# A change to a kernel

A Trainium2 kernel in raw Bass. Each change is traced through the code before it is run; then its result is given, and at the end why.

## The inputs

From the reference program:

~~~python
kernel_name = 'mk_recurrent_d2_jaxref_r8_1ca995'
~~~

The reference program's inputs, by name, type and shape:

~~~text
L0_attn_x: float32 [16, 256, 128]
L0_attn_W: float32 [128, 128]
L0_attn_b: float32 [128]
L0_ffn_shared_gate: float32 [256, 128]
L0_ffn_shared_up: float32 [256, 128]
L0_ffn_shared_down: float32 [128, 256]
L0_ffn_gate_w: float32 [8, 128, 256]
L0_ffn_up_w: float32 [8, 128, 256]
L0_ffn_down_w: float32 [8, 256, 128]
L0_ffn_router_w: float32 [8, 128]
L0_ffn_routing_bias: float32 [8]
L1_attn_Wqkv: float32 [128, 128]
L1_attn_temp: float32 [16, 1]
L1_attn_Wout: float32 [128, 128]
L1_attn_bout: float32 [128]
L1_ffn_Wp1: float32 [128, 128]
L1_ffn_bp1: float32 [128]
L1_ffn_Wp2: float32 [128, 8]
L1_ffn_bp2: float32 [8]
L1_ffn_W1: float32 [8, 128, 256]
L1_ffn_b1: float32 [8, 256]
L1_ffn_W2: float32 [8, 256, 128]
L1_ffn_b2: float32 [8, 128]
L1_ffn_Wo: float32 [128, 128]
L1_ffn_bo: float32 [128]
~~~

## The kernel

This version passes the check below. Parts that the changes do not touch are left out, as marked.

~~~python
from contextlib import ExitStack
import numpy as np
import concourse.bass as bass
from concourse import mybir
F32 = mybir.dt.float32
BF16 = mybir.dt.bfloat16
I32 = mybir.dt.int32
U32 = mybir.dt.uint32
ALU = mybir.AluOpType
ACT = mybir.ActivationFunctionType
AX = mybir.AxisListType.X
NB = 16
NT = 32
NE = 8
NU = 71
NG = 18
ROW = 130
NOWHERE = 1 << 20
EPS = 1e-5
CW, _c = {}, 0
for _n, _w in [("ident", 128), ("dist", 512), ("upper", 128), ("e8", 256), ("unit", 72), ("head", 16)]:
    CW[_n] = (_c, _c + _w)
    _c += _w
CK = _c
# ... lines 25 to 28 left out
AK = _c
# ... lines 30 to 34 left out
DK = _c
EK = 516
class Line:
    def __init__(self, sem):
        self.sem, self.count, self.steps, self.past = sem, 0, [], {}
    def wait(self, *toks):
        for t in toks:
            if t is None:
                continue
            if isinstance(t, list):
                self.wait(*t)
                continue
            sem, v = t
            if self.past.get(sem.name, 0) < v:
                self.past[sem.name] = v
                self.steps.append(lambda e, s=sem, n=v: e.wait_ge(s, n))
    def do(self, fn, *toks):
        self.wait(*toks)
        self.steps.append(fn)
    def tell(self, fn, *toks):
        self.wait(*toks)
        self.count += 1
        self.steps.append(lambda e, f=fn: f(e).then_inc(self.sem, 1))
        return (self.sem, self.count)
    def dma(self, fn, box, *toks):
        self.wait(*toks)
        box[1] += 16
        self.steps.append(lambda e, f=fn, s=box[0]: f(e).then_inc(s, 16))
        return (box[0], box[1])
    def run(self, e):
        for s in self.steps:
            s(e)
def mm(out, lhsT, rhs, start=True, stop=True):
    return lambda e: e.matmul(out, lhsT, rhs, start=start, stop=stop)
def tr(out, in_, ident):
    return lambda e: e.transpose(out, in_, ident)
def act(out, in_, func, bias=0.0, scale=1.0, accum=None):
    if accum is None:
        return lambda e: e.activation(out, in_, func, bias=bias, scale=scale)
    return lambda e: e.activation(out, in_, func, bias=bias, scale=scale, accum_out=accum)
def cp(out, in_):
    return lambda e: e.tensor_copy(out, in_)
def tt(out, a, b, op):
    return lambda e: e.tensor_tensor(out, a, b, op)
def ts(out, a, s1, s2=None, op0=ALU.mult, op1=None):
    if op1 is None:
        return lambda e: e.tensor_scalar(out, a, s1, None, op0)
    return lambda e: e.tensor_scalar(out, a, s1, s2, op0, op1)
def stt(out, a, s, b, op0, op1):
    return lambda e: e.scalar_tensor_tensor(out=out, in0=a, scalar=s, in1=b, op0=op0, op1=op1)
def ttr(out, a, b, op0, op1, init, accum):
    return lambda e: e.tensor_tensor_reduce(out, a, b, 1.0, init, op0, op1, accum)
def red(out, a, op, negate=False):
    if negate:
        return lambda e: e.tensor_reduce(out, a, AX, op, negate=True)
    return lambda e: e.tensor_reduce(out, a, AX, op)
def rcp(out, a):
    return lambda e: e.reciprocal(out, a)
def scan(out, a, b):
    return lambda e: e.tensor_tensor_scan(out, a, b, 0.0, ALU.mult, ALU.add)
def bc(ap, shape):
    return ap.unsqueeze(len(shape) - 1).broadcast_to(shape)
def program(nc, D, out):
    with ExitStack() as ctx:
        def sb(name, shape, dt=F32):
            return ctx.enter_context(nc.sbuf_tensor(name, shape, dt))
        def sem(name):
            return ctx.enter_context(nc.semaphore(name))
        X = sb("X", [128, NT, 128])
        XA = sb("XA", [128, NT, ROW])
        XB = sb("XB", [128, NT, ROW])
        XT = sb("XT", [128, NT * 128])
        FT = sb("FT", [128, NT * 128])
        F = sb("F", [128, NT, 128])
        S = sb("S", [128, NT, 128])
        SH = sb("SH", [128, NT, 128])
        C = sb("C", [128, CK])
        WA = sb("WA", [128, AK])
        WB = sb("WB", [128, 768])
        WE = sb("WE", [128, NE * 768])
        WD = sb("WD", [128, DK])
        DI = sb("DI", [128, 64], I32)
        E = sb("E", [128, 2, 2, 256])
        PR = sb("PR", [128, 2, 2, 256])
        PT = sb("PT", [128, 2, 2, 256])
        ST = sb("ST", [128, NT, 6])
        MV = sb("MV", [128, NT, 2])
        RS = sb("RS", [128, NT])
        NM = sb("NM", [128, NT])
        SU = sb("SU", [128, NT])
        EPSB = sb("EPSB", [128, 1])
        BFC = sb("BFC", [128, 3, 256], BF16)
        RW = sb("RW", [128, 12, 32])
        POS = sb("POS", [128, 2, NT], I32)
        NI = sb("NI", [128, 2, 8], I32)
        EU = sb("EU", [128, 72])
        EUI = sb("EUI", [128, 72], I32)
        ONE = sb("ONE", [128, 256])
        ZB = sb("ZB", [128, ROW])
        XS = sb("XS", [128, 4, 4, ROW])
        XG = sb("XG", [128, 2, 512])
        HT = sb("HT", [128, 3, 256])
        YS = sb("YS", [128, 8, 128])
        SG = FT[:, 0:1536].rearrange("p (a b) -> p a b", a=3)
        HH = FT[:, 1536:3072].rearrange("p (a b) -> p a b", a=3)
# ... lines 140 to 143 left out
        WS = xs_flat[:, 0:4 * EK].rearrange("p (a b) -> p a b", a=4)
        UC = xg_flat[:, 0:504].rearrange("p (u e) -> p u e", e=7)
        JK = xg_flat.rearrange("p (a b) -> p a b", a=4)
        PXP = YS[:, :, :].rearrange("p (a b) d -> p a b d", a=2)
        WE2 = WE[:, 0:4096]
        YC = XB_flat[:, 0:8 * 512].rearrange("p (b q d) -> p b q d", b=8, q=4)
        OT = WE[:, 4096:5120].rearrange("p (a b) -> p a b", a=2)
        LG = WE[:, 5120:5632].rearrange("p (c i h) -> p c i h", c=8, i=4)
        HB = WE[:, 5632:5888].rearrange("p (b h) -> p b h", h=16)
        MX = WE[:, 5888:5952].rearrange("p (c m) -> p c m", c=8)
        SM = sb("SM", [128, 8, 32])
        A1 = sb("A1", [128, 16])
        SEL = sb("SEL", [16, 6, 8])
        SELI = sb("SELI", [16, 8], U32)
        BO3 = sb("BO3", [128, 128])
        PS = [ctx.enter_context(nc.psum_tensor(f"PS{i}", [128, 512], F32)) for i in range(8)]
        xs = nc.dram_tensor("xs_scratch", [NG * 4 * 128, ROW], F32, kind="Internal").ap()
        yc = nc.dram_tensor("yc_scratch", [NB * 128 * 4, 128], F32, kind="Internal").ap()
        def c_(n):
            return C[:, CW[n][0]:CW[n][1]]
        def a_(n):
            return WA[:, AW[n][0]:AW[n][1]]
        def d_(n):
            return WD[:, DW[n][0]:DW[n][1]]
        ident = c_("ident")
        pe, dve, sc, po, sp = (Line(sem(n)) for n in ("pe", "dve", "act", "pool", "sp"))
        box = {}
        def dsem(name):
            if name not in box:
                box[name] = [sem("d_" + name), 0]
            return box[name]
        def load(dst, src, name, *toks):
            return sp.dma(lambda e: e.dma_start(dst, src), dsem(name), *toks)
        def tile(T, t, n=1):
            return T[:, t * 128:(t + n) * 128]
        free = [None] * 8
        x_in = []
        def load_x(c):
            for b in (2 * c, 2 * c + 1):
                tok = load(X[:, 2 * b:2 * b + 2, :].rearrange("p i d -> p (i d)"),
                           D["x"][b].rearrange("(p i) d -> p (i d)", i=2), f"x{c}")
            x_in.append(tok)
        load_x(0)
        l_id = load(C[:, 0:128], D["consts"][:, 0:128], "id")
        l_wa = load(WA[:, :], D["wa"], "wa")
        load_x(1)
        for c in range(2, 8):
            load_x(c)
        l_c = load(C[:, 128:CK], D["consts"][:, 128:CK], "c")
        l_di = load(DI[:, :], D["dest"], "di")
        z1 = po.tell(lambda e: e.memset(ZB[:, :], 0.0))
        z2 = po.tell(lambda e: e.memset(ZB[:, 128:129].bitcast(I32), NOWHERE), z1)
        l_fill = load(xs.rearrange("(u p) r -> p u r", p=128), ZB[:, :].unsqueeze(1).broadcast_to([128, NG * 4, ROW]),
                      "fill", z2, x_in)
        l_wb = load(WB[:, :], D["wb"], "wb")
        l_we = load(WE[:, :], D["we"], "we")
        l_wd = load(WD[:, :], D["wd"], "wd")
        k_eps = po.tell(lambda e: e.memset(EPSB[:, :], EPS))
        k_one = po.tell(lambda e: e.memset(ONE[:, :], 1.0))
        k_bf1 = po.tell(lambda e: e.memset(BFC[:, 1, :], 1.0))
        def stats(T, t0, n, *toks):
            def one(t):
                return lambda e: e.bn_stats(ST[:, t, :], T[:, t, :])
            def two_(t):
                return lambda e: e.bn_aggr(MV[:, t, :], ST[:, t, :])
            a = [dve.tell(one(t), *toks) for t in range(t0, t0 + n)]
            return [dve.tell(two_(t), a[t - t0]) for t in range(t0, t0 + n)][-1]
        xt_done, xa_done, xb_done, sd_done = [], [], [], []
        def spread_in(c):
            t0 = 4 * c
            mv = stats(X, t0, 4, x_in[c])
            sd_done.append(sc.tell(act(RS[:, t0:t0 + 4], MV[:, t0:t0 + 4, 1], ACT.Sqrt, bias=EPSB[:, :]), mv, k_eps))
        def norm_in(c):
            t0 = 4 * c
            rs = dve.tell(rcp(RS[:, t0:t0 + 4], RS[:, t0:t0 + 4]), sd_done[c])
            for t in range(t0, t0 + 4):
                xa = dve.tell(ts(XA[:, t, 0:128], X[:, t, :], MV[:, t, 0:1], RS[:, t:t + 1], ALU.subtract, ALU.mult), rs)
            xa_done.append(xa)
        def turn_in(c):
            k = c % 2
            for j in range(4):
                tok = pe.tell(tr(PS[k][:, j * 128:(j + 1) * 128], XA[:, 4 * c + j, 0:128], ident), xa_done[c], l_id, free[k])
            free[k] = sc.tell(act(tile(XT, 4 * c, 4), PS[k][:, :], ACT.Copy), tok)
            xt_done.append(free[k])
        ft_done, f_done = [], []
        def logits(c):
            for t in range(4 * c, 4 * c + 4):
                tok = pe.tell(mm(PS[2][:, 8 * t:8 * t + 8], tile(XT, t), a_("router")), xt_done[c], l_wa)
            return tok
        def project(c):
            k = 3 + c % 2
            ft = pe.tell(mm(PS[k][:, :], a_("w0"), tile(XT, 4 * c, 4)), free[k])
            free[k] = sc.tell(act(tile(FT, 4 * c, 4), PS[k][:, :], ACT.Identity, bias=a_("b0")), ft, l_wa)
            ft_done.append(free[k])
        def turn_f(c):
            k = 5 + c % 2
            for j in range(4):
                tok = pe.tell(tr(PS[k][:, j * 128:(j + 1) * 128], tile(FT, 4 * c + j), ident), ft_done[c], free[k])
            free[k] = sc.tell(act(F[:, 4 * c:4 * c + 4, :], PS[k][:, :].rearrange("p (t d) -> p t d", d=128), ACT.Copy), tok)
            f_done.append(free[k])
        EARLY = 4
# ... lines 245 to 260 left out
        def et(ap):
            return ap.rearrange("p (e t) -> p e t", e=NE)
        def te(ap):
            return ap.rearrange("p (e t) -> p t e", e=NE)
        def over_e(ap):
            return ap.unsqueeze(1).broadcast_to([128, NE, NT])
        lgs, prob, eq, cand, oh1, oh2, ex, pos = (R8[:, i, :] for i in range(8))
        m1, m2, i1, i2, rw, w1, w2 = (RW[:, i, :] for i in range(7))
# ... lines 269 to 273 left out
        free[2] = q
# ... lines 275 to 282 left out
        def top(p, m, i, oh, tok):
            tok = dve.tell(red(m, te(p), ALU.max), tok)
            tok = dve.tell(tt(et(eq), et(p), over_e(m), ALU.is_equal), tok)
            tok = dve.tell(tt(cand, eq, c_("e8"), ALU.mult), tok)
            tok = dve.tell(red(i, te(cand), ALU.min), tok)
            return dve.tell(tt(et(oh), et(c_("e8")), over_e(i), ALU.is_equal), tok)
# ... lines 289 to 308 left out
        free[7] = dve.tell(tt(pos, within, ex, ALU.add), q)
# ... lines 310 to 319 left out
        def scatter(dst, idx, src, name, bound, *toks):
            return po.dma(lambda e: e.indirect_dma_start(
                out=dst, out_offset=bass.IndirectOffsetOnAxis(ap=idx, axis=0), in_=src, in_offset=None,
                bounds_check=bound, oob_is_err=False), dsem(name), *toks)
# ... lines 324 to 347 left out
        def turn_p(b):
            k, kb = 3 + b % 2, b % 2
            for j in range(2):
                for i in range(2):
                    tok = pe.tell(tr(PS[k][:, j * 256 + i * 128:j * 256 + (i + 1) * 128],
                                     PR[:, kb, i, j * 128:(j + 1) * 128], ident), ex_done[b], free[k])
            pt_done[b] = tok
            free[k] = dve.tell(cp(PT[:, kb, :, :], PS[k][:, :].rearrange("p (j i) -> p j i", j=2)), tok, pv_read.get(b - 2))
# ... lines 356 to 376 left out
        def up(j):
            c, f = divmod(j, 2)
            k = 2 * (j % 2)
            g = pe.tell(mm(PS[k][:, :], WB[:, f * 128:(f + 1) * 128], tile(XT, 4 * c, 4)), l_wb, free[k])
            u = pe.tell(mm(PS[k + 1][:, :], WB[:, 256 + f * 128:256 + (f + 1) * 128], tile(XT, 4 * c, 4)), free[k + 1])
            free[k] = sc.tell(act(SG[:, j % 3, :], PS[k][:, :], ACT.Silu), g, sg_read.get(j - 3), sc_done[NB - 1],
                              sg_read.get(("e", NU - 1)))
            free[k + 1] = dve.tell(tt(HH[:, j % 3, :], SG[:, j % 3, :], PS[k + 1][:, :], ALU.mult), u, free[k],
                                   h_read.get(j - 3), ehr.get(NU - 1))
            sg_read[j] = h_done[j] = free[k + 1]
        def down(c):
            k = 4 + c % 2
            for t in range(4):
                for f in range(2):
                    tok = pe.tell(mm(PS[k][:, t * 128:(t + 1) * 128], HH[:, (2 * c + f) % 3, t * 128:(t + 1) * 128],
                                     WB[:, 512 + f * 128:512 + (f + 1) * 128], start=f == 0, stop=f == 1),
                                  h_done[2 * c + 1], free[k])
            h_read[2 * c] = h_read[2 * c + 1] = tok
            free[k] = sc.tell(act(SH[:, 4 * c:4 * c + 4, :], PS[k][:, :].rearrange("p (t d) -> p t d", d=128), ACT.Copy), tok)
            return free[k]
        def shared(c0, c1):
            for j in range(2 * c0, 2 * c1):
                up(j)
                if j % 2 == 0 and j > 2 * c0:
                    down(j // 2 - 1)
            return down(c1 - 1)
        LATE = 5
        shared(0, LATE)
        JL = 2 * LATE - 1
# ... lines 406 to 409 left out
        def fetch(g):
            n = nu[g]
            xs_in[g] = load(XS[:, g % 4, 0:n, :], xs[g * 512:g * 512 + n * 128, :].rearrange("(u p) r -> p u r", p=128),
                            f"xs{g % 4}", dispatched, xs_read.get(g - 4), y_out.get(4 * (g - 4) + 3))
        def turn_x(g):
            for j in range(nu[g]):
                tok = pe.tell(tr(PS[6][:, j * 128:(j + 1) * 128], XS[:, g % 4, j, 0:128], ident), xs_in[g], free[6])
            xs_read[g] = tok
            free[6] = sc.tell(act(XG[:, g % 2, 0:nu[g] * 128], PS[6][:, 0:nu[g] * 128], ACT.Copy), tok, xg_read.get(g - 2))
            xg_done[g] = free[6]
        reg = {}
        def pick(u):
            def f(e):
                reg[u] = e.value_load(EUI[0:1, u:u + 1], min_val=0, max_val=7 * 768)
            pe.do(f, experts, l_we)
        def gate_up(u):
            g, j = divmod(u, 4)
            k = u % 3
            pick(u)
            tok = pe.tell(lambda e: e.matmul(PS[k][:, :], XG[:, g % 2, j * 128:(j + 1) * 128], WE[:, bass.ds(reg[u], 512)],
                                             start=True, stop=True), xg_done[g], free[k])
            if j == nu[g] - 1:
                xg_read[g] = tok
            a = sc.tell(act(SG[:, u % 3, 0:256], PS[k][:, 0:256], ACT.Silu), tok, sg_read.get(("e", u - 3)), sg_read[JL])
            free[k] = dve.tell(tt(HH[:, u % 3, 0:256], SG[:, u % 3, 0:256], PS[k][:, 256:512], ALU.mult), a,
                               ehr.get(u - 3), h_read[JL])
            sg_read[("e", u)] = eh_done[u] = free[k]
        def turn_h(u):
            k = 3 + u % 2
            for f in range(2):
                tok = pe.tell(tr(PS[k][:, f * 128:(f + 1) * 128], HH[:, u % 3, f * 128:(f + 1) * 128], ident),
                              eh_done[u], free[k])
            ehr[u] = tok
            free[k] = dve.tell(cp(HT[:, u % 3, :], PS[k][:, 0:256]), tok, ht_read.get(u - 3))
            ht_done[u] = free[k]
        def down_e(u):
            g, j = divmod(u, 4)
            k = (5, 7)[u % 2]
            for f in range(2):
                tok = pe.tell(lambda e, f=f: e.matmul(PS[k][:, 0:128], HT[:, u % 3, f * 128:(f + 1) * 128],
                                                      WE[:, bass.ds(reg[u] + (512 + f * 128), 128)],
                                                      start=f == 0, stop=f == 1), ht_done[u], free[k])
            ht_read[u] = tok
            free[k] = sc.tell(act(YS[:, u % 8, :], PS[k][:, 0:128], ACT.Copy, scale=XS[:, g % 4, j, 129:130]), tok,
                              y_out.get(u - 8))
            ys_done[u] = free[k]
            y_out[u] = scatter(yc, XS[:, g % 4, j, 128:129].bitcast(U32), YS[:, u % 8, :], f"y{u % 8}", NB * 128 * 4 - 1,
                               ys_done[u])
        for g in range(3):
            fetch(g)
        turn_x(0)
        for u in range(NU + 3):
            if u < NU:
                gate_up(u)
                if u % 4 == 2 and u // 4 + 1 < NG:
                    turn_x(u // 4 + 1)
                if u % 4 == 3 and u // 4 + 3 < NG:
                    fetch(u // 4 + 3)
            if 2 <= u < NU + 2:
                turn_h(u - 2)
            if u >= 3:
                down_e(u - 3)
        routed = [y_out[u] for u in range(NU - 8, NU)]
        sh_done = shared(LATE, 8)
        NC = 8
        WT, W2, XNB = FT, WE2, SH
        yin, yt_read = {}, {}
        x1_mid, xn_done, xt1_done = {}, {}, {}
        bo3 = dve.tell(ts(BO3[:, :], d_("bo"), 0.3), l_wd)
        def four(T, c):
            return T[:, 4 * c:4 * c + 4, 0:128]
        def collect(c):
            for b in (2 * c, 2 * c + 1):
                yin[c] = load(YC[:, b % 8, :, :].rearrange("p q d -> p (q d)"),
                              yc.rearrange("(b p q) d -> b p (q d)", b=NB, q=4)[b], f"yt{b % 8 // 2}",
                              routed, yt_read.get(c - 4), dispatched)
        def end0(c):
            y = YC[:, 2 * (c % 4):2 * (c % 4) + 2, :, :].rearrange("p b (i s) d -> p b i s d", s=2)
            F4 = four(F, c).rearrange("p (b i) d -> p b i d", b=2)
            e = po if c % 2 else dve
            a = e.tell(tt(F4, y[:, :, :, 0, :], y[:, :, :, 1, :], ALU.add), yin[c], pv_read[NB - 1])
            yt_read[c] = a
            return a
        def gate0(c, a):
            t = dve.tell(tt(four(SH, c), four(SH, c), four(F, c), ALU.add), a, sh_done)
            return sc.tell(act(four(F, c), four(SH, c), ACT.Silu), t)
        def rest0(c):
            m = po.tell(tt(four(F, c), four(F, c), four(S, c), ALU.mult), gated[c], s_done[NB - 1])
            x1 = po.tell(tt(four(X, c), four(X, c), four(F, c), ALU.add), m)
            mv = stats(X, 4 * c, 4, x1)
            t = slice(4 * c, 4 * c + 4)
            rooted[c] = sc.tell(act(RS[:, t], MV[:, t, 1], ACT.Sqrt, bias=EPSB[:, :]), mv)
        def norm1(c):
            r = slice(4 * c, 4 * c + 4)
            rs = dve.tell(rcp(RS[:, r], RS[:, r]), rooted[c])
            for t in range(4 * c, 4 * c + 4):
                xn_done[c] = dve.tell(ts(XA[:, t, 0:128], X[:, t, :], MV[:, t, 0:1], RS[:, t:t + 1], ALU.subtract,
                                         ALU.mult), rs)
        def turn1(c):
            k = c % 2
            for i in range(4):
                tok = pe.tell(tr(PS[k][:, i * 128:(i + 1) * 128], XA[:, 4 * c + i, 0:128], ident), xn_done[c], free[k])
            free[k] = sc.tell(act(tile(XT, 4 * c, 4), PS[k][:, :], ACT.Copy), tok)
            xt1_done[c] = free[k]
        N2, RN, DOT, SPI = (SM[:, i, 0:16] for i in range(4))
        HM = SM[:, 4, 0:16]
        hm = dve.tell(tt(HM, c_("head"), d_("temp"), ALU.mult), l_wd, l_c)
        w_done, hb_done, lg_done, px_done, px_read, ot_done, ot_read, s1_done, w2_read = ({} for _ in range(9))
        heads_in, heads_out, n2_done, heads_ps = {}, {}, {}, {}
        def w2v(b):
            return W2[:, b * 256:(b + 1) * 256]
        def proj(c):
            k = 2 + c % 2
            tok = pe.tell(mm(PS[k][:, :], d_("qkv"), tile(XT, 4 * c, 4)), xt1_done[c], l_wd, free[k])
            for h in range(2):
                b = 2 * c + h
                n2 = sc.tell(act(w2v(b), PS[k][:, h * 256:(h + 1) * 256], ACT.Square, accum=N2[:, b:b + 1]),
                             tok, routed)
            free[k] = sc.tell(act(tile(WT, 4 * c, 4), PS[k][:, :], ACT.Copy), routed, h_read[15])
            w_done[c] = free[k]
            n2_done[c] = n2
        def weigh(c):
            bb, n2 = slice(2 * c, 2 * c + 2), n2_done[c]
            r = dve.tell(ts(RN[:, bb], N2[:, bb], 1e-24, None, ALU.max), n2)
            r = dve.tell(rcp(RN[:, bb], RN[:, bb]), r)
            hb_done[c] = dve.tell(tt(HB[:, bb, :], HM.unsqueeze(1).broadcast_to([128, 2, 16]),
                                     bc(RN[:, bb], [128, 2, 16]), ALU.mult), r, hm)
        def heads(c):
            k = 4 + c % 2
            for i in range(4):
                b = 2 * c + i // 2
                tok = pe.tell(mm(PS[k][:, i * 16:(i + 1) * 16], w2v(b)[:, i % 2 * 128:(i % 2 + 1) * 128], HB[:, b, :]),
                              hb_done[c], free[k])
            heads_ps[c] = tok
        def center(c):
            k = 4 + c % 2
            lg = PS[k][:, 0:64].rearrange("p (i h) -> p i h", i=4)
            m = dve.tell(red(MX[:, c, 0:4], lg, ALU.max), heads_ps[c])
            free[k] = dve.tell(tt(LG[:, c, :, :], lg, bc(MX[:, c, 0:4], [128, 4, 16]), ALU.subtract), m)
            heads_in[c] = free[k]
        def soft(c):
            heads_out[c] = sc.tell(act(LG[:, c, :, :], LG[:, c, :, :], ACT.Exp), heads_in[c])
        def share(c):
            m = dve.tell(red(MX[:, c, 4:8], LG[:, c, :, :], ALU.add), heads_out[c])
            m = dve.tell(rcp(MX[:, c, 4:8], MX[:, c, 4:8]), m)
            px_done[c] = dve.tell(tt(PXP[:, c % 2, :, :].rearrange("p i (h d) -> p i h d", d=8),
                                     bc(LG[:, c, :, :], [128, 4, 16, 8]),
                                     MX[:, c, 4:8].unsqueeze(2).unsqueeze(3).broadcast_to([128, 4, 16, 8]), ALU.mult),
                                  m, px_read.get(c - 2))
        def spread(c):
            k, ks = c % 2, 6
            for i in range(4):
                tok = pe.tell(tr(PS[k][:, i * 128:(i + 1) * 128], PXP[:, c % 2, i, :], ident), px_done[c], free[k])
            for i in range(4):
                t2 = pe.tell(mm(PS[ks][:, i // 2:i // 2 + 1], PXP[:, c % 2, i, :], ONE[:, 0:1], start=i % 2 == 0,
                                stop=i % 2 == 1), free[ks])
            px_read[c] = t2
            bb = slice(2 * c, 2 * c + 2)
            q = dve.tell(ts(SPI[:, bb], PS[ks][:, 0:2], 1e-8, None, ALU.add), t2)
            free[ks] = q
            d = []
            for h in range(2):
                b = 2 * c + h
                d.append(dve.tell(ttr(JK[:, b % 4, :], PS[k][:, h * 256:(h + 1) * 256], w2v(b), ALU.mult, ALU.add, 0.0,
                                      DOT[:, b:b + 1]), tok))
            q = dve.tell(rcp(SPI[:, bb], SPI[:, bb]), q)
            q = dve.tell(tt(DOT[:, bb], DOT[:, bb], SPI[:, bb], ALU.mult), q, d)
            q = dve.tell(ts(DOT[:, bb], DOT[:, bb], 1.0, None, ALU.add), q)
            q = dve.tell(rcp(DOT[:, bb], DOT[:, bb]), q)
            for h in range(2):
                b = 2 * c + h
                free[k] = dve.tell(stt(OT[:, c % 2, h * 256:(h + 1) * 256], PS[k][:, h * 256:(h + 1) * 256],
                                       DOT[:, b:b + 1], tile(WT, 2 * b, 2), ALU.mult, ALU.mult),
                                   q, w_done[c], ot_read.get(c - 2))
            ot_done[c] = free[k]
        def out1(c):
            k = 7
            for i in range(4):
                tok = pe.tell(mm(PS[k][:, i * 128:(i + 1) * 128], OT[:, c % 2, i * 128:(i + 1) * 128], d_("wout")),
                              ot_done[c], free[k])
            ot_read[c] = tok
            free[k] = dve.tell(tt(four(S, c), d_("bout").unsqueeze(1).broadcast_to([128, 4, 128]),
                                  PS[k][:, :].rearrange("p (i d) -> p i d", d=128), ALU.subtract), tok)
            s1_done[c] = free[k]
        for c in range(4):
            collect(c)
        gated, rooted, halves_in = {}, {}, {}
        for c in range(NC + 1):
            if c < NC:
                halves_in[c] = end0(c)
                if c + 4 < NC:
                    collect(c + 4)
            if c:
                gated[c - 1] = gate0(c - 1, halves_in[c - 1])
        for i in range(NC + 1):
            if i < NC:
                rest0(i)
            if 1 <= i:
                norm1(i - 1)
            if 3 <= i:
                weigh(i - 3)
            if 4 <= i:
                center(i - 4)
            if 1 <= i:
                turn1(i - 1)
            if 2 <= i:
                proj(i - 2)
            if 3 <= i:
                heads(i - 3)
        tok = pe.tell(mm(PS[7][:, 0:16], d_("wp1"), XT[:, 255::256]), l_wd, [xt1_done[c] for c in range(NC)], free[7])
        a1 = sc.tell(act(A1[:, :], PS[7][:, 0:16], ACT.Gelu, bias=d_("bp1")), tok)
        proj(7)
        weigh(6)
        heads(6)
        center(5)
        tok = pe.tell(mm(PS[7][0:16, 0:8], A1[:, :], d_("wp2")), a1)
        lt = SEL[:, 0, :]
        tok = dve.tell(tt(lt, PS[7][0:16, 0:8], d_("bp2")[0:16, :], ALU.add), tok)
        free[7] = tok
        tok = dve.tell(red(SEL[:, 1, 0:1], lt, ALU.max, negate=True), tok)
        tok = sc.tell(act(SEL[:, 2, :], lt, ACT.Exp, bias=SEL[:, 1, 0:1], accum=SEL[:, 3, 0:1]), tok)
        early = 6
        for c in range(early):
            soft(c)
        weigh(7)
        center(6)
        heads(7)
        tok = dve.tell(rcp(SEL[:, 3, 0:1], SEL[:, 3, 0:1]), tok)
        tok = dve.tell(ts(SEL[:, 2, :], SEL[:, 2, :], SEL[:, 3, 0:1]), tok)
        tok = dve.tell(lambda e: e.max(SEL[:, 4, :], SEL[:, 2, :]), tok)
        chosen = dve.tell(lambda e: e.max_index(SELI[:, :], SEL[:, 4, :], SEL[:, 2, :]), tok)
        ws_in, ws_read = {}, {}
        def expert1(b):
            s = b % 4
            def f(e):
                v = e.value_load(SELI[b:b + 1, 0:1], min_val=0, max_val=7)
                return e.dma_start(WS[:, s, :], D["w1"][bass.ds(v, 1)].rearrange("o p k -> p (o k)"))
            ws_in[b] = sp.dma(f, dsem(f"ws{s}"), chosen, routed, ws_read.get(b - 4))
        for b in range(4):
            expert1(b)
        H1 = E
        RT = PT
        xnb_done, h1_done, h1_read, rt_done, rt_read, t_done = {}, {}, {}, {}, {}, {}
        for c in range(NC):
            xnb_done[c] = po.tell(tt(four(XNB, c), four(XA, c), BO3[:, :].unsqueeze(1).broadcast_to([128, 4, 128]), ALU.add),
                                  xn_done[c], bo3)
        def ff_up(b):
            k, s = 2 + b % 2, b % 4
            for f in range(2):
                tok = pe.tell(mm(PS[k][:, f * 256:(f + 1) * 256], WS[:, s, f * 128:(f + 1) * 128], tile(XT, 2 * b, 2)),
                              ws_in[b], free[k])
            for f in range(2):
                free[k] = sc.tell(act(H1[:, b % 2, f, :], PS[k][:, f * 256:(f + 1) * 256], ACT.Gelu,
                                      bias=WS[:, s, 512 + f:513 + f]), tok, h1_read.get(b - 2))
            h1_done[b] = free[k]
        def ff_down(b):
            k, s = 4, b % 4
            for f in range(2):
                tok = pe.tell(mm(PS[k][:, 0:256], WS[:, s, 256 + f * 128:256 + (f + 1) * 128], H1[:, b % 2, f, :],
                                 start=f == 0, stop=f == 1), h1_done[b], free[k])
            h1_read[b] = tok
            free[k] = sc.tell(act(RT[:, b % 2, 0, :], PS[k][:, 0:256], ACT.Identity, bias=WS[:, s, 514:515]), tok,
                              rt_read.get(b - 2))
            rt_done[b] = ws_read[b] = free[k]
            if b + 4 < NB:
                expert1(b + 4)
        def ff_out(b):
            k, h, c = 5, b % 2, b // 2
            for i in range(2):
                tok = pe.tell(mm(PS[k][:, (2 * h + i) * 128:(2 * h + i + 1) * 128], RT[:, b % 2, 0, i * 128:(i + 1) * 128],
                                 d_("wo")), rt_done[b], free[k])
            rt_read[b] = tok
            if h == 1:
                free[k] = dve.tell(stt(four(XNB, c), PS[k][:, :].rearrange("p (i d) -> p i d", i=4), 0.3,
                                       four(XNB, c), ALU.mult, ALU.add), tok, xnb_done[c])
                t_done[c] = free[k]
        stored = []
        def end1(c, last):
            g = sc.tell(act(four(F, c), four(XNB, c), ACT.Silu), t_done[c])
            e = dve if last else po
            m = e.tell(tt(four(F, c), four(F, c), four(S, c), ALU.mult), g, s1_done[c])
            a = e.tell(tt(four(X, c), four(X, c), four(F, c), ALU.add), m)
            for b in (2 * c, 2 * c + 1):
                stored.append(load(out[b].rearrange("(p i) d -> p (i d)", i=2),
                                   X[:, 2 * b:2 * b + 2, :].rearrange("p i d -> p (i d)"), "out", a))
        share(0)
        share(1)
        center(7)
        for c in range(early, NC):
            soft(c)
        for b in range(NB + 3):
            if b % 2 == 0 and b < NB:
                c = b // 2
                spread(c)
                if c + 2 < NC:
                    share(c + 2)
            if b < NB:
                ff_up(b)
            if b % 2 == 1 and b < NB:
                out1(b // 2)
            if 1 <= b < NB + 1:
                ff_down(b - 1)
            if 2 <= b < NB + 2:
                ff_out(b - 2)
                if b - 2 == 11:
                    for c in range(5):
                        end1(c, False)
        for c in range(5, NC):
            end1(c, c != 5)
        sp.wait(stored[-1], dispatched, l_fill, [y_out[u] for u in range(NU)])
        block = ctx.enter_context(nc.Block())
        @block.sync
        def _(e):
            sp.run(e)
        @block.tensor
        def _(e):
            pe.run(e)
        @block.vector
        def _(e):
            dve.run(e)
        @block.scalar
        def _(e):
            sc.run(e)
        @block.gpsimd
        def _(e):
            po.run(e)
# ... lines 736 to 738 left out
    def put(name, a):
        c[:, CW[name][0]:CW[name][1]] = a
# ... lines 741 to 751 left out
def layout(a):
    def rep(v):
        return np.broadcast_to(v.reshape(1, -1), (128, v.size))
    def halves(m):
        return np.concatenate([m[0:128], m[128:256]], axis=1)
# ... lines 757 to 763 left out
    wd = np.concatenate([a["L1_attn_Wqkv"].T, a["L1_attn_Wout"].T, a["L1_ffn_Wp1"], a["L1_ffn_Wp2"],
                         a["L1_ffn_bp1"].reshape(128, 1), rep(a["L1_ffn_bp2"]), rep(temp), rep(a["L1_attn_bout"]),
                         a["L1_ffn_Wo"], rep(a["L1_ffn_bo"])], axis=1)
    w1 = np.stack([np.concatenate([a["L1_ffn_W1"][e], halves(a["L1_ffn_W2"][e]), a["L1_ffn_b1"][e].reshape(2, 128).T,
                                   a["L1_ffn_b2"][e].reshape(128, 1), np.zeros((128, 1), np.float32)], axis=1)
                   for e in range(8)])
    return {"x": a["L0_attn_x"], "consts": consts, "dest": dest, "wa": wa, "wb": wb, "we": we, "wd": wd, "w1": w1}
def kernel(**inputs):
    import concourse.bacc as bacc
    from concourse.bass_utils import run_bass_kernel_spmd as run
    nc = bacc.Bacc("TRN2", target_bir_lowering=False, num_devices=1)
    arrays = {n: np.ascontiguousarray(v) for n, v in layout({k: np.asarray(v) for k, v in inputs.items()}).items()}
    aps = {n: nc.dram_tensor(f"in_{n}", v.shape, mybir.dt.from_np(v.dtype), kind="ExternalInput").ap()
           for n, v in arrays.items()}
    out = nc.dram_tensor("out_0", (16, 256, 128), F32, kind="ExternalOutput").ap()
    program(nc, aps, out)
    r = run(nc, [{f"in_{n}": v for n, v in arrays.items()}], core_ids=[0])
    return r.results[0]["out_0"]
~~~

## The check

Each version is built for the chip and then run in the instruction-level simulator with its race detector on. The run must end, and the outputs must be finite and agree with the reference within bounds. A version can fail by a data race, a semaphore race, a deadlock, NaN or inf, wrong values, a read of memory that it has not written, or a refusal by the build. The simulator fills memory that was never written with NaN and refuses most reads of bytes that still belong to an earlier tile.

## Change 1, to the kernel above

~~~diff
--- before.py
+++ after.py
@@ -153,8 +153,8 @@
         MX = WE[:, 5888:5952].rearrange("p (c m) -> p c m", c=8)
         SM = sb("SM", [128, 8, 32])
         A1 = sb("A1", [128, 16])
-        SEL = sb("SEL", [16, 6, 8])
-        SELI = sb("SELI", [16, 8], U32)
+        SEL = sb("SEL", [8, 2, 5, 8])
+        SELI = sb("SELI", [8, 2, 8], U32)
         BO3 = sb("BO3", [128, 128])
         PS = [ctx.enter_context(nc.psum_tensor(f"PS{i}", [128, 512], F32)) for i in range(8)]
         xs = nc.dram_tensor("xs_scratch", [NG * 4 * 128, ROW], F32, kind="Internal").ap()
@@ -474,8 +474,11 @@
         NC = 8
         WT, W2, XNB = FT, WE2, SH
         yin, yt_read = {}, {}
-        x1_mid, xn_done, xt1_done = {}, {}, {}
+        x1_done, x1_mid, xn_done, xt1_done = {}, {}, {}, {}
+        HALF = 4
+        turned = [0]
         bo3 = dve.tell(ts(BO3[:, :], d_("bo"), 0.3), l_wd)
+        half_b = dve.tell(ts(d_("bout"), d_("bout"), 0.5), l_wd)
         def four(T, c):
             return T[:, 4 * c:4 * c + 4, 0:128]
         def collect(c):
@@ -496,9 +499,14 @@
         def rest0(c):
             m = po.tell(tt(four(F, c), four(F, c), four(S, c), ALU.mult), gated[c], s_done[NB - 1])
             x1 = po.tell(tt(four(X, c), four(X, c), four(F, c), ALU.add), m)
-            mv = stats(X, 4 * c, 4, x1)
-            t = slice(4 * c, 4 * c + 4)
-            rooted[c] = sc.tell(act(RS[:, t], MV[:, t, 1], ACT.Sqrt, bias=EPSB[:, :]), mv)
+            x1_done[c] = x1
+        def stats1(c):
+            x1_mid[c] = stats(X, 4 * c, 4, x1_done[c])
+        def root1(c, n=1):
+            t = slice(4 * c, 4 * c + 4 * n)
+            r = sc.tell(act(RS[:, t], MV[:, t, 1], ACT.Sqrt, bias=EPSB[:, :]), x1_mid[c + n - 1])
+            for i in range(c, c + n):
+                rooted[i] = r
         def norm1(c):
             r = slice(4 * c, 4 * c + 4)
             rs = dve.tell(rcp(RS[:, r], RS[:, r]), rooted[c])
@@ -506,7 +514,7 @@
                 xn_done[c] = dve.tell(ts(XA[:, t, 0:128], X[:, t, :], MV[:, t, 0:1], RS[:, t:t + 1], ALU.subtract,
                                          ALU.mult), rs)
         def turn1(c):
-            k = c % 2
+            k = c % 2 if c < HALF else 1 - turned[0] % 2
             for i in range(4):
                 tok = pe.tell(tr(PS[k][:, i * 128:(i + 1) * 128], XA[:, 4 * c + i, 0:128], ident), xn_done[c], free[k])
             free[k] = sc.tell(act(tile(XT, 4 * c, 4), PS[k][:, :], ACT.Copy), tok)
@@ -519,7 +527,7 @@
         def w2v(b):
             return W2[:, b * 256:(b + 1) * 256]
         def proj(c):
-            k = 2 + c % 2
+            k = 2 + c % 2 if c < HALF else 7
             tok = pe.tell(mm(PS[k][:, :], d_("qkv"), tile(XT, 4 * c, 4)), xt1_done[c], l_wd, free[k])
             for h in range(2):
                 b = 2 * c + h
@@ -534,15 +542,17 @@
             r = dve.tell(rcp(RN[:, bb], RN[:, bb]), r)
             hb_done[c] = dve.tell(tt(HB[:, bb, :], HM.unsqueeze(1).broadcast_to([128, 2, 16]),
                                      bc(RN[:, bb], [128, 2, 16]), ALU.mult), r, hm)
+        def heads_bank(c):
+            return 4 + c % 2 if c < HALF else 6
         def heads(c):
-            k = 4 + c % 2
+            k = heads_bank(c)
             for i in range(4):
                 b = 2 * c + i // 2
                 tok = pe.tell(mm(PS[k][:, i * 16:(i + 1) * 16], w2v(b)[:, i % 2 * 128:(i % 2 + 1) * 128], HB[:, b, :]),
                               hb_done[c], free[k])
             heads_ps[c] = tok
         def center(c):
-            k = 4 + c % 2
+            k = heads_bank(c)
             lg = PS[k][:, 0:64].rearrange("p (i h) -> p i h", i=4)
             m = dve.tell(red(MX[:, c, 0:4], lg, ALU.max), heads_ps[c])
             free[k] = dve.tell(tt(LG[:, c, :, :], lg, bc(MX[:, c, 0:4], [128, 4, 16]), ALU.subtract), m)
@@ -557,7 +567,8 @@
                                      MX[:, c, 4:8].unsqueeze(2).unsqueeze(3).broadcast_to([128, 4, 16, 8]), ALU.mult),
                                   m, px_read.get(c - 2))
         def spread(c):
-            k, ks = c % 2, 6
+            k, ks = c % 2, 7
+            turned[0] = c
             for i in range(4):
                 tok = pe.tell(tr(PS[k][:, i * 128:(i + 1) * 128], PXP[:, c % 2, i, :], ident), px_done[c], free[k])
             for i in range(4):
@@ -588,8 +599,8 @@
                 tok = pe.tell(mm(PS[k][:, i * 128:(i + 1) * 128], OT[:, c % 2, i * 128:(i + 1) * 128], d_("wout")),
                               ot_done[c], free[k])
             ot_read[c] = tok
-            free[k] = dve.tell(tt(four(S, c), d_("bout").unsqueeze(1).broadcast_to([128, 4, 128]),
-                                  PS[k][:, :].rearrange("p (i d) -> p i d", d=128), ALU.subtract), tok)
+            free[k] = dve.tell(stt(four(S, c), PS[k][:, :].rearrange("p (i d) -> p i d", d=128), -0.5,
+                                   d_("bout").unsqueeze(1).broadcast_to([128, 4, 128]), ALU.mult, ALU.add), tok, half_b)
             s1_done[c] = free[k]
         for c in range(4):
             collect(c)
@@ -601,56 +612,68 @@
                     collect(c + 4)
             if c:
                 gated[c - 1] = gate0(c - 1, halves_in[c - 1])
-        for i in range(NC + 1):
-            if i < NC:
-                rest0(i)
-            if 1 <= i:
+        def select_in(g):
+            tok = pe.tell(mm(PS[7][:, 0:8], d_("wp1"), XT[:, 255 + 2048 * g:2048 * (g + 1):256]), l_wd,
+                          [xt1_done[c] for c in range(HALF * g, HALF * (g + 1))], free[7])
+            a = sc.tell(act(A1[:, 8 * g:8 * g + 8], PS[7][:, 0:8], ACT.Gelu, bias=d_("bp1")), tok)
+            free[7] = a
+            return a
+        def select_mid(g, a1):
+            tok = pe.tell(mm(PS[7][0:8, 16:24], A1[:, 8 * g:8 * g + 8], d_("wp2")), a1, free[7])
+            tok = dve.tell(tt(SEL[:, g, 0, :], PS[7][0:8, 16:24], d_("bp2")[0:8, :], ALU.add), tok)
+            free[7] = tok
+            tok = dve.tell(red(SEL[:, g, 1, 0:1], SEL[:, g, 0, :], ALU.max, negate=True), tok)
+            sel_in[g] = sc.tell(act(SEL[:, g, 2, :], SEL[:, g, 0, :], ACT.Exp, bias=SEL[:, g, 1, 0:1],
+                                    accum=SEL[:, g, 3, 0:1]), tok)
+        def select_out(g):
+            tok = dve.tell(rcp(SEL[:, g, 3, 0:1], SEL[:, g, 3, 0:1]), sel_in[g])
+            tok = dve.tell(ts(SEL[:, g, 2, :], SEL[:, g, 2, :], SEL[:, g, 3, 0:1]), tok)
+            tok = dve.tell(lambda e: e.max(SEL[:, g, 4, :], SEL[:, g, 2, :]), tok)
+            chosen[g] = dve.tell(lambda e: e.max_index(SELI[:, g, :], SEL[:, g, 4, :], SEL[:, g, 2, :]), tok)
+            experts1()
+        sel_in, chosen, ws_in, ws_read = {}, {}, {}, {}
+        def expert1(b):
+            s, g = b % 4, b // 8
+            def f(e):
+                v = e.value_load(SELI[b % 8:b % 8 + 1, g, 0:1], min_val=0, max_val=7)
+                return e.dma_start(WS[:, s, :], D["w1"][bass.ds(v, 1)].rearrange("o p k -> p (o k)"))
+            ws_in[b] = sp.dma(f, dsem(f"ws{s}"), chosen[g], routed, ws_read.get(b - 4))
+        def experts1():
+            b = len(ws_in)
+            while b < NB and b // 8 in chosen and (b < 4 or b - 4 in ws_read):
+                expert1(b)
+                b = len(ws_in)
+        for c in range(NC):
+            rest0(c)
+        for i in range(HALF + 4):
+            if i < HALF:
+                stats1(i)
+                root1(i)
+            if 1 <= i <= HALF:
                 norm1(i - 1)
-            if 3 <= i:
+            if 3 <= i < HALF + 3:
                 weigh(i - 3)
             if 4 <= i:
                 center(i - 4)
-            if 1 <= i:
+            if 1 <= i <= HALF:
                 turn1(i - 1)
-            if 2 <= i:
+            if i == HALF:
+                a1 = select_in(0)
+            if 2 <= i < HALF + 2:
                 proj(i - 2)
-            if 3 <= i:
+            if i == HALF + 1:
+                stats1(HALF)
+                select_mid(0, a1)
+            if 3 <= i < HALF + 3:
                 heads(i - 3)
-        tok = pe.tell(mm(PS[7][:, 0:16], d_("wp1"), XT[:, 255::256]), l_wd, [xt1_done[c] for c in range(NC)], free[7])
-        a1 = sc.tell(act(A1[:, :], PS[7][:, 0:16], ACT.Gelu, bias=d_("bp1")), tok)
-        proj(7)
-        weigh(6)
-        heads(6)
-        center(5)
-        tok = pe.tell(mm(PS[7][0:16, 0:8], A1[:, :], d_("wp2")), a1)
-        lt = SEL[:, 0, :]
-        tok = dve.tell(tt(lt, PS[7][0:16, 0:8], d_("bp2")[0:16, :], ALU.add), tok)
-        free[7] = tok
-        tok = dve.tell(red(SEL[:, 1, 0:1], lt, ALU.max, negate=True), tok)
-        tok = sc.tell(act(SEL[:, 2, :], lt, ACT.Exp, bias=SEL[:, 1, 0:1], accum=SEL[:, 3, 0:1]), tok)
-        early = 6
-        for c in range(early):
+        for c in range(HALF):
             soft(c)
-        weigh(7)
-        center(6)
-        heads(7)
-        tok = dve.tell(rcp(SEL[:, 3, 0:1], SEL[:, 3, 0:1]), tok)
-        tok = dve.tell(ts(SEL[:, 2, :], SEL[:, 2, :], SEL[:, 3, 0:1]), tok)
-        tok = dve.tell(lambda e: e.max(SEL[:, 4, :], SEL[:, 2, :]), tok)
-        chosen = dve.tell(lambda e: e.max_index(SELI[:, :], SEL[:, 4, :], SEL[:, 2, :]), tok)
-        ws_in, ws_read = {}, {}
-        def expert1(b):
-            s = b % 4
-            def f(e):
-                v = e.value_load(SELI[b:b + 1, 0:1], min_val=0, max_val=7)
-                return e.dma_start(WS[:, s, :], D["w1"][bass.ds(v, 1)].rearrange("o p k -> p (o k)"))
-            ws_in[b] = sp.dma(f, dsem(f"ws{s}"), chosen, routed, ws_read.get(b - 4))
-        for b in range(4):
-            expert1(b)
+        stats1(HALF + 1)
+        select_out(0)
         H1 = E
         RT = PT
         xnb_done, h1_done, h1_read, rt_done, rt_read, t_done = {}, {}, {}, {}, {}, {}
-        for c in range(NC):
+        def widen(c):
             xnb_done[c] = po.tell(tt(four(XNB, c), four(XA, c), BO3[:, :].unsqueeze(1).broadcast_to([128, 4, 128]), ALU.add),
                                   xn_done[c], bo3)
         def ff_up(b):
@@ -671,51 +694,92 @@
             free[k] = sc.tell(act(RT[:, b % 2, 0, :], PS[k][:, 0:256], ACT.Identity, bias=WS[:, s, 514:515]), tok,
                               rt_read.get(b - 2))
             rt_done[b] = ws_read[b] = free[k]
-            if b + 4 < NB:
-                expert1(b + 4)
+            experts1()
         def ff_out(b):
             k, h, c = 5, b % 2, b // 2
             for i in range(2):
                 tok = pe.tell(mm(PS[k][:, (2 * h + i) * 128:(2 * h + i + 1) * 128], RT[:, b % 2, 0, i * 128:(i + 1) * 128],
                                  d_("wo")), rt_done[b], free[k])
             rt_read[b] = tok
-            if h == 1:
+            v = [PS[k][:, 256 * i:256 * i + 256].rearrange("p (i d) -> p i d", i=2) for i in range(2)]
+            if c == NC - 1:
+                t_done[b] = dve.tell(stt(XNB[:, 2 * b:2 * b + 2, :], v[h], 0.3, XNB[:, 2 * b:2 * b + 2, :], ALU.mult, ALU.add),
+                                     tok, xnb_done[c])
+                if h == 1:
+                    free[k] = t_done[b]
+            elif h == 1:
                 free[k] = dve.tell(stt(four(XNB, c), PS[k][:, :].rearrange("p (i d) -> p i d", i=4), 0.3,
                                        four(XNB, c), ALU.mult, ALU.add), tok, xnb_done[c])
-                t_done[c] = free[k]
+                t_done[b - 1] = t_done[b] = free[k]
         stored = []
-        def end1(c, last):
-            g = sc.tell(act(four(F, c), four(XNB, c), ACT.Silu), t_done[c])
+        def end1(b, n, last):
+            r = slice(2 * b, 2 * b + 2 * n)
+            g = sc.tell(act(F[:, r, :], XNB[:, r, :], ACT.Tanh, scale=0.5), t_done[b])
+            g = dve.tell(stt(F[:, r, :], F[:, r, :], 1.0, XNB[:, r, :], ALU.add, ALU.mult), g)
             e = dve if last else po
-            m = e.tell(tt(four(F, c), four(F, c), four(S, c), ALU.mult), g, s1_done[c])
-            a = e.tell(tt(four(X, c), four(X, c), four(F, c), ALU.add), m)
-            for b in (2 * c, 2 * c + 1):
-                stored.append(load(out[b].rearrange("(p i) d -> p (i d)", i=2),
-                                   X[:, 2 * b:2 * b + 2, :].rearrange("p i d -> p (i d)"), "out", a))
-        share(0)
-        share(1)
-        center(7)
-        for c in range(early, NC):
-            soft(c)
+            m = e.tell(tt(F[:, r, :], F[:, r, :], S[:, r, :], ALU.mult), g, s1_done[b // 2])
+            a = e.tell(tt(X[:, r, :], X[:, r, :], F[:, r, :], ALU.add), m)
+            for i in range(b, b + n):
+                stored.append(load(out[i].rearrange("(p i) d -> p (i d)", i=2),
+                                   X[:, 2 * i:2 * i + 2, :].rearrange("p i d -> p (i d)"), "out", a))
+        for c in range(HALF):
+            widen(c)
+        def shares():
+            c = len(px_done)
+            while c < NC and c in heads_out and (c < 2 or c - 2 in px_read):
+                share(c)
+                c = len(px_done)
+        shares()
+        def late(i):
+            H = HALF
+            if i == 0:
+                stats1(H + 2)
+            if i == 1:
+                stats1(H + 3)
+                root1(H, 4)
+            if 2 <= i < 6:
+                norm1(H + i - 2)
+            if 3 <= i < 7:
+                turn1(H + i - 3)
+            if i == 6:
+                hold.append(select_in(1))
+            if 4 <= i < 8:
+                proj(H + i - 4)
+            if i == 7:
+                select_mid(1, hold[0])
+            if 6 <= i < 10:
+                center(H + i - 6)
+            if 5 <= i < 9:
+                weigh(H + i - 5)
+                heads(H + i - 5)
+            if i == 9:
+                for c in range(H, NC):
+                    soft(c)
+                    widen(c)
+                shares()
+                select_out(1)
+        hold, step = [], 0
         for b in range(NB + 3):
             if b % 2 == 0 and b < NB:
                 c = b // 2
                 spread(c)
-                if c + 2 < NC:
-                    share(c + 2)
+                shares()
             if b < NB:
                 ff_up(b)
             if b % 2 == 1 and b < NB:
                 out1(b // 2)
+            for _ in range(2 if b > 0 else 1):
+                if step < 10:
+                    late(step)
+                    step += 1
             if 1 <= b < NB + 1:
                 ff_down(b - 1)
             if 2 <= b < NB + 2:
                 ff_out(b - 2)
-                if b - 2 == 11:
-                    for c in range(5):
-                        end1(c, False)
-        for c in range(5, NC):
-            end1(c, c != 5)
+            if b >= 4 and b % 2 == 0 and b < NB + 2:
+                end1(b - 4, 2, False)
+            if b >= NB + 1:
+                end1(b - 3, 1, True)
         sp.wait(stored[-1], dispatched, l_fill, [y_out[u] for u in range(NU)])
         block = ctx.enter_context(nc.Block())
         @block.sync
~~~

### Trace

1. The hunks, in order.
 - `SEL` becomes [8,2,5,8] and `SELI` [8,2,8]: 128 and 32 bytes more per partition.
 - `HALF = 4`, `turned` and `x1_done` are new; `half_b` halves `d_("bout")` in place in WD.
 - `rest0` loses its statistics to `stats1`, and `root1(c, n)` takes the square roots.
 - `turn1` takes bank `1 - turned[0] % 2` for c >= 4. `proj` takes bank 7 and `heads`/`center` bank 6 for c >= 4. `spread` moves `ks` from 6 to 7.
 - `out1` writes 0.5*(bout - PS) into S.
 - Expert selection is split into `select_in/mid/out(g)`, on bank 7. `expert1`/`experts1` index `SELI[b % 8, g]` on semaphores ws0 to ws3.
 - The main loop covers chunks 0 to 3; `late(0..9)` runs the rest inside the feed-forward loop. `widen` and `shares` replace straight loops.
 - `ff_out` splits the last chunk by batch on bank 5; `end1(b, n, last)` uses Tanh.

2. Deadlock. Every wait takes a token returned by an instruction emitted earlier, and each Line replays in emission order. Emission order is therefore itself a valid schedule, so no cycle can form. What remains is missing keys and missing waits.

3. First loop, i = 0..7. `stats1`/`root1` run at i = 0..3, `norm1(i-1)` and `turn1(i-1)` at 1..4, `proj(i-2)` at 2..5, `weigh` and `heads(i-3)` at 3..6, `center(i-4)` at 4..7. `select_in(0)` at i = 4 follows `turn1(3)`, so xt1_done[0..3] exist. `x1_mid[4]` comes at i = 5, `x1_mid[5]` after the loop. All keys are present.

4. Late steps. Trip b = 0 runs step 0, b = 1 steps 1 and 2, b = 2 steps 3 and 4, b = 3 steps 5 and 6, b = 4 steps 7 and 8, b = 5 step 9. `root1(4, 4)` in step 1 waits on x1_mid[7], the newest vector token, which covers the older ones; it writes RS 16:32. `norm1(4)` is step 2, `turn1(4)` step 3, `proj(4)` step 4, `heads(4)` step 5, `center(4)` step 6. At step 6 `center(4)` comes before `heads(5)`, and `heads(5)` waits for the `free[6]` it set. Step 9 has `center(7)` before `soft(7)`.

5. Banks 0 and 1. `turn1(4..7)` runs at b = 2 and 3 with turned = 1, so k = 0. It waits on `free[0]` left by `spread(0)`, and `spread(2)` at b = 4 waits on the copy's token. Closed by `xn_done[c], free[k]`.

6. Bank 7 is shared by `spread`, `out1`, `proj(4..7)` and both selections. Does any user skip the guard? `select_mid` writes columns 16:24 and waits `a1, free[7]`; `proj` ends with `free[k] = sc.tell(...)`, later than both Square reads on the same queue; `spread` sets `free[ks] = q`; `out1` sets its own. Each one waits and renews.

7. Experts. `select_out(0)` issues experts 0..3. `ff_down(0)` at b = 1 issues expert 4, and `ff_down(3)` at b = 4 issues 7. At b = 5, `select_out(1)` finds batch 8 wanting ws_read[4], which is not there yet; `ff_down(4)` in the same trip then issues expert 8. `ff_up(8)` at b = 8 has its key. The last is expert 15, from `ff_down(11)` at b = 12. Slot reuse is held by `ws_read.get(b - 4)`. Column slices 255:2048:256 and 2303:4096:256 give eight columns each.

8. `shares`. Chunks 0 and 1 go at once, 2 after `spread(0)`, 3 after `spread(1)`, 4 at step 9 (px_read[2] exists from b = 4), 5 after `spread(3)`, 6 after `spread(4)`, 7 after `spread(5)`. `spread(4)` at b = 8 finds px_done[4].

9. Arithmetic of the ending. Silu(x) = x(1 + tanh(x/2))/2. F becomes (tanh + 1)*x, and S becomes -0.5*PS + 0.5*bout, so the product equals the old one. `half_b` is waited for in `out1`. The new `stt` reads one PSUM input and one SBUF input, which the VectorE rule in the Trainium skill's PSUM page allows.

10. Indices of the ending. At b = 4, 6, ..., 16 `end1(b - 4, 2)` covers batches 0..13; b = 17 and 18 take 14 and 15. t_done[14] is set at trip 16, t_done[15] at trip 17, s1_done[7] at trip 15. S, F, X and XNB overwrites follow their earlier readers: the vector queue waited for `x1_done[c]`, and `rest0` on the Pool queue waited for `gated[c]`.

11. Bank 5 in `ff_out`. For chunks 0..6 two batches are written, one read follows at h == 1, and `free[5]` is set there. For chunk 7 the first batch now reads at once: `t_done[b] = dve.tell(stt(XNB[:, 2 * b:2 * b + 2, :], v[h], ...` with b = 14 reads PS[5] columns 0:256. `free[k]` is renewed only under `if h == 1`. At trip 17 `ff_out(15)` writes PS[5] columns 256:512 on `rt_done[b], free[k]`, where `free[5]` is still chunk 6's token. Is the read of batch 14 ordered before that write by another path?

12. Following the paths. Trip 16 emits `ff_down(15)` (PE, then the ScalarE copy that is rt_done[15]), then `ff_out(14)` (PE, then the vector read), then `end1(12, 2)`. rt_done[15] precedes the vector read in emission and cannot depend on it. ScalarE first waits for t_done[14] in `end1(14, 1)`, after rt_done[15]. In trip 17 the PE queue holds only `ff_out(15)`, with no vector token newer than chunk 6's. Nothing orders the two.

13. What this means. The bytes are disjoint, and a start=True matmul clears bits, not data, so the values would survive on bytes alone. The Trainium skill's PSUM page, however, makes a TensorE write and a VectorE read on one bank and quadrant at once a collision even at disjoint columns, and asks for guards per bank. Both accesses use all 128 partitions of bank 5. Their timing is close: PE needs only rt_done[15], a ScalarE copy started after `ff_down(15)`, while the vector queue starts its read after `ff_out(14)`, which PE runs straight after `ff_down(15)`.

14. Weighing. Key order, slot reuse, the other banks and the arithmetic hold. The fault found is the unordered pair on PSUM bank 5 between batches 14 and 15: certain as a missing edge, possible as an overlap in time. It counts as a failure if the check works by bank, not only by byte. The forecast is a data race of the bank-conflict kind; a pass remains possible if only overlapping bytes are compared.

Verdict before the run: it fails with a data race (chance of passing: 37 in 100).

### Result

The version failed with a data race.

~~~text
PsumBankConflict: PSUM bank conflict (core 0): PE WRITE(PS5) and the earlier DVE READ(PS5) both use PSUM bank 5, partitions 0-31, and nothing orders them: the earlier instruction is DVE instruction #718 and engine PE is only synchronized with DVE instructions through #717.
Prior Instruction I-4837 : DVE TensorScalarPtr wait:S[pool]>=43 out=[dt.float32@SH_set+3584:[[4096, 128], [1, 256]]] in=[dt.float32@PS5_set:[[512, 128], [1, 256]], 0.3, dt.float32@SH_set+3584:[[4096, 128], [1, 256]]] op0=AluOpType.mult reverse0=False op1=AluOpType.add reverse1=False apply_transpose=False is_tensor_scalar_addr=False is_scalar_tensor_tensor=True is_tensor_tensor_scan=False negate_second_output=False  update:S[dve]++1
Current Instruction I-3617 :  PE Matmult wait:S[act]>=392 out=[dt.float32@PS5_set+256:[[512, 128], [1, 128]]] in=[dt.float32@WD_set+545:[[801, 128], [1, 128]], dt.float32@PT_set+512:[[1024, 128], [1, 128]]] start_tensor_calc=True stop_tensor_calc=True tile_size=(128, 128) tile_position=(0, 0)  update:S[pe]++1
~~~

## Trying a fix

Steps 11 and 12 found this fault. DVE #718, reading `PS5` columns 0:256 into `SH_set+3584`, is batch 14's read; the PE write at `PS5_set+256` is `ff_out(15)`. #717, the last DVE instruction known to PE, is chunk 6's read, the stale `free[5]`.

~~~diff
--- before.py
+++ after.py
@@ -706,6 +706,5 @@
                 t_done[b] = dve.tell(stt(XNB[:, 2 * b:2 * b + 2, :], v[h], 0.3, XNB[:, 2 * b:2 * b + 2, :], ALU.mult, ALU.add),
                                      tok, xnb_done[c])
-                if h == 1:
-                    free[k] = t_done[b]
+                free[k] = t_done[b]
             elif h == 1:
                 free[k] = dve.tell(stt(four(XNB, c), PS[k][:, :].rearrange("p (i d) -> p i d", i=4), 0.3,
~~~

`ff_out(15)` now waits for batch 14's vector read before it writes bank 5, so the reported pair is ordered. That read depends on `ff_out(14)` and `xnb_done[7]`, both emitted earlier, so no cycle arises, and no memory or arithmetic changes. The other bank 5 reads already renew `free[k]` before the next chunk. The remaining risk is a second fault in the large reordering that the first one hid; steps 2 to 10 make that less likely. Chance of passing: 90 in 100.

The patched version passed the check.

The run confirms that renewing `free[5]` after batch 14's read orders the pair and that no second fault shows in the check; the patched version was not run on a chip. The patch cures the fault and adds no order beyond the pair. It gives up the overlap of that read with the matmuls of `ff_out(15)`. Passing them `t_done.get(b - 1)` as a further token should give the same order, but was not run.

## Why change 1 failed

The rule that decides the case comes from the message and from the Trainium skill's PSUM page alike: the unit to guard is a bank and quadrant, not the bytes touched, so disjoint columns do not help.

In the kernel before the change, the single read at `h == 1` followed both batches' writes, and its token guarded the next chunk.

A chip can be harmed: the page measured a TensorE write against a VectorE read in one bank and quadrant, disjoint columns included, raising `PSUM_COLLISION` with wrong read data. That these two overlap in time is possible but was not measured.

The trace in hindsight. Steps 11 and 12 decided the case and hold; they rest on no left-out lines. The result settles step 14's doubt: the check works by bank, not by overlapping bytes. The other banks, step 7's experts and step 10's ending are supported by the patched version, which differs from the failing one only in `ff_out` and passed.

To carry over. When one read of a PSUM bank after several writes is split into earlier partial reads, check that each partial read is ordered before the next matmul into the same bank and quadrant, by its token or by another path, even where the columns are disjoint.
